# A change to a kernel

A Trainium2 kernel in raw Bass. Each change is traced through the code before it is run; then its result is given, and at the end why.

## The inputs

From the reference program:

~~~python
kernel_name = 'mk_flamingo_gated_d1_seqx_r4_1cbab5'
~~~

The reference program's inputs, by name, type and shape:

~~~text
x: float32 [2, 1024, 256]
ctx_1024: float32 [2, 64, 256]
g_xattn: float32 [1]
g_ffn: float32 [1]
L0_xattn_Wq: float32 [256, 1024]
L0_xattn_Wk: float32 [256, 1024]
L0_xattn_Wv: float32 [256, 1024]
L0_xattn_Wo: float32 [1024, 256]
L0_xattn_bo: float32 [256]
L0_ffn_gate_w: float32 [256, 8]
L0_ffn_w1: float32 [8, 256, 1024]
L0_ffn_b1: float32 [8, 1024]
L0_ffn_w2: float32 [8, 1024, 256]
L0_ffn_b2: float32 [8, 256]
~~~

## The kernel

This version passes the check below. Parts that the changes do not touch are left out, as marked.

~~~python
import concourse.bass as bass
from concourse import mybir
from contextlib import ExitStack
def gated_cross_attention_moe_kernel(nc, x, ctx_tokens, g_xattn, g_ffn, Wq, Wk, Wv, Wo, bo,
                                     gate_w, w1, b1, w2, b2, out):
    f32 = mybir.dt.float32
    f32r = mybir.dt.float32r
    u32 = mybir.dt.uint32
    i32 = mybir.dt.int32
    ALU = mybir.AluOpType
    ACT = mybir.ActivationFunctionType
    AX = mybir.AxisListType.X
    ds = bass.ds
    P = 128
    B, S, D = x.shape
# ... lines 16 to 19 left out
    E, _, F = w1.shape
    TOP = 2
    NT = B * S // P
    TB = S // P
    KD = D // P
    NP = HD // P
    NF = F // P
    HM = H * M
    CH = 512
    NCH = S // CH
    BANK = 512
    NQ = B * TOP
    SCALE = DH ** -0.5
    EPS = 1e-5
    LEAD, LAG = 2, 3
# ... lines 35 to 45 left out
    xt = place("xt", [P, NT, D])
# ... lines 47 to 50 left out
    stats1 = place("stats1", [P, NT, 6])
    stats2 = stats1
    mean1 = place("mean1", [P, NT])
    rstd1 = place("rstd1", [P, NT])
    mean2 = place("mean2", [P, NT])
    rstd2 = place("rstd2", [P, NT])
    ve = place("ve", [P, TB])
    dm = place("dm", [P, TB])
    nu = place("nu", [P, TB])
    half_bits = place("half_bits", [P, TB], i32)
# ... lines 61 to 75 left out
    swt = place("swt", [P, NQ])
# ... lines 77 to 90 left out
    stage_w1 = [place("stage_w1_0", [P, KD, F], at=first2)]
    stage_w2 = [place("stage_w2_0", [P, NF, D], at=first2)]
    w1_hi = [place("w1_hi_0", [P, KD, F], f32r, at=first2)]
    w1_lo = [place("w1_lo_0", [P, KD, F], f32r, at=first2)]
    w2_hi = [place("w2_hi_0", [P, NF, D], f32r, at=first2)]
    w2_lo = [place("w2_lo_0", [P, NF, D], f32r, at=first2)]
# ... lines 97 to 100 left out
    yb = place("yb", [P, 2, D], at=first3)
# ... lines 102 to 116 left out
    w1_hi.append(place("w1_hi_1", [P, KD, F], f32r, at=second2))
    w1_lo.append(place("w1_lo_1", [P, KD, F], f32r, at=second2))
    w2_hi.append(place("w2_hi_1", [P, NF, D], f32r, at=second2))
    w2_lo.append(place("w2_lo_1", [P, NF, D], f32r, at=second2))
# ... lines 121 to 124 left out
    def as_f32(ap):
        return ap.bitcast(f32)
    stack = ExitStack()
    with stack:
        ps = stack.enter_context(nc.psum_tensor("ps", [P, 8, BANK], f32))
        def sem(name):
            return stack.enter_context(nc.semaphore(name))
        ld_ctx, ld_wk, ld_wq, ld_wv, ld_wo = (sem("ld_" + n) for n in ("ctx", "wk", "wq", "wv", "wo"))
        ld_x = [sem(f"ld_x_{b}") for b in range(B)]
        ld_small, ld_b12 = sem("ld_small"), sem("ld_b12")
        ident_ready, zeros_ready, rows_ready = sem("ident_ready"), sem("zeros_ready"), sem("rows_ready")
        tanh_done, tgbo_ready = sem("tanh_done"), sem("tgbo_ready")
        grp_done, grp_act, grp_dve = sem("grp_done"), sem("grp_act"), sem("grp_dve")
        grp_hi = sem("grp_hi")
        stats_done, ln_step = sem("stats_done"), sem("ln_step")
        ln_ready, xc_ready = sem("ln_ready"), sem("xc_ready")
        xn_ready, xT_done, xhi_ready, xlo_ready = (
            sem(n) for n in ("xn_ready", "xT_done", "xhi_ready", "xlo_ready"))
        scores_done, head_done, max_done, sub_done, exp_done, sum_done, recip_done, mul_done = (
            sem(n) for n in ("scores_done", "head_done", "max_done", "sub_done", "exp_done", "sum_done",
                             "recip_done", "mul_done"))
        pT_done, phi_ready, plo_ready, out_done, x1a_done, x1_done = (
            sem(n) for n in ("pT_done", "phi_ready", "plo_ready", "out_done", "x1a_done", "x1_done"))
        y_ready, yT_done, yhi_ready, ylo_ready = (
            sem(n) for n in ("y_ready", "yT_done", "yhi_ready", "ylo_ready"))
# ... lines 150 to 160 stand in the diff
                  + [("A", i) for i in range(8)] + [("vT", i) for i in range(2)]
                  + [("VW", i) for i in range(8)])
        number = {g: n for n, g in enumerate(groups)}
        EARLY = number[("vT", 0)]
        GRP_BANK = {g: n % 8 if n < EARLY else 4 + (n - EARLY) % 3 for n, g in enumerate(groups)}
# ... lines 166 to 173 left out
        def wait_group_read(eng, kind, i):
            who, n = reader[(kind, i)]
            eng.wait_ge(grp_act if who == "act" else grp_dve, n)
        LOGITS = [0, 6]
        STEPS = list(range(-LEAD, NT + LAG))
        Y_FROM = TB + LAG + 1
# ... lines 180 to 186 stand in the diff
                if s < LOOP0:
                    step(s, s % 2)
            with eng.Fori(0, (LOOP1 - LOOP0) // 2) as i:
                step(LOOP0 + i * 2, 0)
                step(LOOP0 + 1 + i * 2, 1)
            for s in STEPS:
                if s >= LOOP1:
                    if s == Y_FROM:
# ... lines 195 to 200 stand in the diff
        def active(t):
            return not isinstance(t, int) or 0 <= t < NT
        def wait_pos(eng, s, v):
            if not isinstance(v, int) or v > 0:
                eng.wait_ge(s, v)
        block = stack.enter_context(nc.Block())
        @block.sync
        def _(sp):
            def load_x(b):
                sp.dma_start(xt[:, b * TB:(b + 1) * TB, :],
                             xf[b * S:(b + 1) * S, :].rearrange("(t p) d -> p t d", p=P)).then_inc(ld_x[b], 16)
            sp.dma_start(ctx_sb[:, :], ctx_tokens.rearrange("b m d -> (b m) d")).then_inc(ld_ctx, 16)
            sp.dma_start(wk_sb[:, :, :], Wk.rearrange("(k p) n -> p k n", p=P)).then_inc(ld_wk, 16)
            sp.dma_start(wq_sb[:, :, :], Wq.rearrange("(k p) n -> p k n", p=P)).then_inc(ld_wq, 16)
            load_x(0)
            sp.dma_start(wv_sb[:, :, :], Wv.rearrange("(k p) n -> p k n", p=P)).then_inc(ld_wv, 16)
            sp.dma_start(wo_sb[:, :, :], Wo.rearrange("(k p) n -> p k n", p=P)).then_inc(ld_wo, 16)
            load_x(1)
            sp.wait_ge(grp_done, len(groups))
            sp.dma_start(b1_sb[:, :], b1).then_inc(ld_b12, 16)
            sp.dma_start(b2_sb[:, :], b2).then_inc(ld_b12, 16)
            for q in range(NQ):
                b, slot = q // TOP, q % TOP
# ... lines 224 to 236 stand in the diff
                             xt[:, ds(i * 2, 2), :]).then_inc(stored, 16)
            sp.wait_ge(stored, 16 * (NT // 2))
        @block.gpsimd
        def _(pool):
            nc.gpsimd.memset(ident[:, :], 0.0).then_inc(zeros_ready, 1)
# ... lines 242 to 247 left out
            for e in range(E):
                last = nc.gpsimd.memset(iota_row[:, e:e + 1], float(e))
            last.then_inc(rows_ready, 1)
            def step(s, par):
                t = s - 1
                if active(t):
# ... lines 254 to 256 left out
                    nc.gpsimd.tensor_tensor(pr, pr, rs[:, q, :].unsqueeze(2).broadcast_to([P, H, M]),
                                            ALU.mult).then_inc(mul_done, 1)
                t = s + LEAD
                if active(t):
                    wait_pos(pool, xT_done, t - 1)
                    tile = xt[:, ds(t, 1), :].rearrange("p o d -> p (o d)")
                    nc.gpsimd.tensor_tensor(xn[:, par, :], tile, mean1[:, ds(t, 1)].broadcast_to([P, D]),
                                            ALU.subtract).then_inc(xc_ready, 1)
                    pool.wait_ge(xc_ready, t + 1)
                    nc.gpsimd.tensor_tensor(xn[:, par, :], xn[:, par, :], rstd1[:, ds(t, 1)].broadcast_to([P, D]),
# ... lines 267 to 272 stand in the diff
            act.dma_start(gg[:, 1:2], g_ffn.rearrange("(o n) -> o n", o=1).broadcast_to([P, 1])).then_inc(ld_small, 16)
            act.dma_start(bo_row[:, :], bo.rearrange("(o n) -> o n", o=1)).then_inc(ld_small, 16)
            act.dma_start(gate_sb[:, :, :], gate_w.rearrange("(k p) e -> p k e", p=P)).then_inc(ld_small, 16)
            def y_high(t, bank, c0, until):
                act.wait_ge(yT_done, until)
                for k in range(KD):
                    last = nc.scalar.activation(yT_hi[:, k, t * P:(t + 1) * P],
                                                ps[:, bank, c0 + k * P:c0 + (k + 1) * P],
                                                ACT.Copy, accum_out=ysum[:, k, t:t + 1])
                last.then_inc(yhi_ready, 1)
            def route(b):
                act.wait_ge(route_sub, b + 1)
                nc.scalar.activation(row[:, 2, :], row[:, 1, :], ACT.Exp).then_inc(route_exp, 1)
            def group(kind, i):
                n = number[(kind, i)]
                bank = ps[:, GRP_BANK[(kind, i)], :]
                if kind in ("kT", "vT") and i % 2 == 0:
# ... lines 290 to 292 left out
                    for h in range(2):
                        r = slice(h * DH, (h + 1) * DH)
                        last = nc.scalar.activation(
                            dst[r, 4 * i:4 * i + 4, :, h * M:(h + 1) * M],
                            bank[r, :].rearrange("p (m b j) -> p m b j", m=4, b=B), ACT.Copy,
                            scale=SCALE if kind == "kT" else 1.0)
                    last.then_inc(grp_act, 1)
                if kind == "wqT" and i % 2 == 0:
                    act.wait_ge(grp_done, n + 1)
                    nc.scalar.activation(wqT[:, 2 * i:2 * i + 2, :],
                                         bank.rearrange("p (m c) -> p m c", m=2), ACT.Copy).then_inc(grp_act, 1)
                if kind == "A":
# ... lines 305 to 307 left out
                    nc.scalar.activation(dst, bank.rearrange("p (m b x) -> p m b x", m=2, b=B),
                                         ACT.Copy).then_inc(grp_hi, 1)
                if kind == "VW":
                    act.wait_ge(grp_done, n + 1)
                    nc.scalar.activation(vw[:, 2 * i:2 * i + 2, 0:D], bank.rearrange("p (m n) -> p m n", m=2),
                                         ACT.Copy, scale=tg[:, 0:1]).then_inc(grp_hi, 1)
# ... lines 314 to 317 left out
            def value_groups():
# ... lines 319 to 321 left out
            def step(s, par):
                t = s - 2
                if active(t):
                    for half in range(2):
                        act.wait_ge(pT_done, 2 * t + half + 1)
                        if half == 0:
                            wait_pos(act, out_done, t - 1)
                        nc.scalar.activation(pT_hi[:, par, 4 * half:4 * half + 4, :],
                                             ps[:, 4 + half, :].rearrange("p (m i) -> p m i", m=4),
                                             ACT.Copy).then_inc(phi_ready, 1)
                for y in norm_tiles(s):
                    y_high(y, 7, y % 2 * D, norm_tiles(s)[-1] + 1)
# ... lines 334 to 339 left out
                if active(t):
# ... lines 341 to 343 left out
                    nc.scalar.activation(xT_hi[:, q, :, :], ps[:, 7, 0:D].rearrange("p (k i) -> p k i", k=KD),
                                         ACT.Copy).then_inc(xhi_ready, 1)
                t = s
                if active(t):
                    act.wait_ge(max_done, t + 1)
                    wait_pos(act, pT_done, 2 * (t - 1))
                    for h in range(H // 2, H):
                        c0 = h * M
                        last = nc.scalar.activation(sx[:, par, c0:c0 + M], ps[:, 2 * par + 1, c0 - BANK:c0 - BANK + M],
                                                    ACT.Exp, bias=mx[:, par, h:h + 1],
# ... lines 354 to 367 stand in the diff
                    if b > 0:
                        act.wait_ge(oTT_done, (b - 1) * (TB // 2) + (c + 1) * (TB // 2 // NCH))
                    for d in range(KD):
                        nc.scalar.activation(oT[:, d, c * CH:(c + 1) * CH], ps[:, 2 * c + d, :], ACT.Identity,
                                             bias=b2sel[:, b, d:d + 1]).then_inc(oT_ready, 1)
            act.sem_inc(gelu_done, FREE_BANKS)
            for q in range(NQ):
                b, slot = q // TOP, q % TOP
                if slot == 0 and b > 0:
# ... lines 377 to 383 stand in the diff
                        act.wait_ge(hlo_ready, n + 1)
                        nc.scalar.activation(gel[:, f % 2, :], ps[:, 4 + f % 2, :], ACT.Gelu,
                                             bias=b1sel[:, b, f, slot:slot + 1]).then_inc(gelu_done, 1)
                        if q + 1 < NQ:
# ... lines 388 to 399 stand in the diff
            ln = [0]
            def link(ins):
# ... lines 402 to 435 stand in the diff
                if kind == "ctxT":
                    dve.wait_ge(grp_done, n + 1)
                    nc.vector.tensor_copy(ctxT[:, :, :], bank[:, 0:D].rearrange("p (k i) -> p k i", k=KD)).then_inc(grp_dve, 1)
                if kind in ("kT", "vT") and i % 2 == 1:
# ... lines 440 to 442 left out
                    for h in range(2):
                        r = slice(h * DH, (h + 1) * DH)
                        last = nc.vector.tensor_scalar(
                            dst[r, 4 * i:4 * i + 4, :, h * M:(h + 1) * M],
                            bank[r, :].rearrange("p (m b j) -> p m b j", m=4, b=B),
                            SCALE if kind == "kT" else 1.0, None, ALU.mult)
# ... lines 449 to 453 left out
                if kind == "A" and i == 3:
                    x_stats(0)
                if kind == "A":
# ... lines 457 to 460 left out
                    nc.vector.tensor_tensor(view[1], bank.rearrange("p (m b x) -> p m b x", m=2, b=B),
                                            as_f32(view[0]), ALU.subtract).then_inc(grp_dve, 1)
                if kind == "VW":
                    dve.wait_ge(grp_hi, 8 + i + 1)
                    nc.vector.scalar_tensor_tensor(vw[:, 2 * i:2 * i + 2, D:2 * D],
                                                   bank.rearrange("p (m n) -> p m n", m=2), tg[:, 0:1],
                                                   as_f32(vw[:, 2 * i:2 * i + 2, 0:D]), ALU.mult,
                                                   ALU.subtract).then_inc(grp_dve, 1)
            for g in groups[:EARLY]:
                group(*g)
            def value_groups():
                dve.wait_ge(tanh_done, 1)
                nc.vector.tensor_scalar(bo_parts[:, 0:D], bo_row[:, :], tg[0:1, 0:1], None, ALU.mult).then_inc(tgbo_ready, 1)
                dve.wait_ge(tgbo_ready, 1)
                nc.vector.scalar_tensor_tensor(bo_parts[:, D:2 * D], bo_row[:, :], tg[0:1, 0:1],
# ... lines 476 to 482 stand in the diff
                t = s - LAG
                if active(t):
                    tile = xt[:, ds(t, 1), :].rearrange("p o d -> p (o d)")
                    dve.wait_ge(out_done, t + 1)
                    nc.vector.tensor_tensor(tile, ps[:, 6, D:2 * D], tile, ALU.add).then_inc(x1a_done, 1)
                    dve.wait_ge(x1a_done, t + 1)
                    nc.vector.tensor_tensor(tile, ps[:, 6, 0:D], tile, ALU.add).then_inc(x1_done, 1)
                    dve.wait_ge(x1_done, t + 1)
                    nc.vector.bn_stats(stats2[:, ds(t, 1), :].rearrange("p o s -> p (o s)"), tile).then_inc(stats_done, 1)
                t = s - 2
                if active(t):
                    for half in range(2):
                        dve.wait_ge(phi_ready, 2 * t + half + 1)
                        nc.vector.tensor_tensor(pT_lo[:, par, 4 * half:4 * half + 4, :],
                                                ps[:, 4 + half, :].rearrange("p (m i) -> p m i", m=4),
                                                as_f32(pT_hi[:, par, 4 * half:4 * half + 4, :]),
                                                ALU.subtract).then_inc(plo_ready, 1)
                t = s - 1
                if active(t):
                    q = (par - 1) % 2
                    dve.wait_ge(exp_done, t + 1)
                    nc.vector.tensor_reduce(sm[:, q, 0:H // 2], sx[:, q, 0:BANK].rearrange("p (h m) -> p h m", m=M),
                                            AX, ALU.add).then_inc(sum_done, 1)
# ... lines 506 to 509 left out
                for y in norm_tiles(s):
                    y_low(y, 7, y % 2 * D, norm_tiles(s)[-1] + 1)
# ... lines 512 to 517 left out
                if active(t):
                    q = (par + 1) % 2
                    dve.wait_ge(xhi_ready, t + 1)
                    nc.vector.tensor_tensor(xT_lo[:, q, :, :], ps[:, 7, 0:D].rearrange("p (k i) -> p k i", k=KD),
                                            as_f32(xT_hi[:, q, :, :]), ALU.subtract).then_inc(xlo_ready, 1)
                t = s
                if active(t):
                    dve.wait_ge(max_done, t + 1)
                    wait_pos(dve, pT_done, 2 * (t - 1))
                    nc.vector.tensor_tensor(sx[:, par, 0:BANK].rearrange("p (h m) -> p h m", m=M),
                                            sc[:, 0:H // 2, :],
# ... lines 529 to 534 stand in the diff
                wait_pos(dve, yT_done, done)
                nc.vector.tensor_scalar(yb[:, t % 2, :], xt[:, t, :], mean2[:, t:t + 1], rstd2[:, t:t + 1],
                                        ALU.subtract, ALU.mult).then_inc(y_ready, 1)
            def y_low(t, bank, c0, until):
                dve.wait_ge(yhi_ready, until)
                nc.vector.tensor_tensor(yT_lo[:, :, t * P:(t + 1) * P],
                                        ps[:, bank, c0:c0 + D].rearrange("p (k i) -> p k i", k=KD),
                                        as_f32(yT_hi[:, :, t * P:(t + 1) * P]), ALU.subtract).then_inc(ylo_ready, 1)
            def norm_begins():
                dve.wait_ge(stats_done, NT + TB)
# ... lines 545 to 564 stand in the diff
                link(nc.vector.reciprocal(row[:, 8, 0:1], row[:, 7, 0:1]))
                link(nc.vector.tensor_scalar(row[:, 9, 0:TOP], row[:, 4, 0:TOP], row[:, 8, 0:1], None, ALU.mult))
                link(nc.vector.tensor_scalar(row[:, 13, 0:TOP], row[:, 9, 0:TOP], tg[0:1, 1:2], None, ALU.mult))
                for slot in range(TOP):
                    last = nc.vector.tensor_scalar(hot[:, slot, :], iota_row[:, :], row[:, 6, slot:slot + 1],
                                                   None, ALU.is_equal)
                link(last)
                link(nc.vector.tensor_scalar(hot[:, TOP, :], hot[:, 0, :], row[:, 13, 0:1], None, ALU.mult))
                nc.vector.scalar_tensor_tensor(hot[:, TOP, :], hot[:, 1, :], row[:, 13, 1:2], hot[:, TOP, :],
                                               ALU.mult, ALU.add).then_inc(hot_ready, 1)
            def route_read(b):
                dve.wait_ge(hotT_done, b + 1)
                nc.vector.tensor_copy(hotT[:, :], ps[0:E, LOGITS[b], 16:16 + TOP + 1]).then_inc(hotT_ready, 1)
                dve.wait_ge(sel_done, b + 1)
                sel = ps[:, LOGITS[b] + 1, :]
                nc.vector.tensor_copy(b1sel[:, b, :, :], sel[:, 0:NF * TOP].rearrange("p (f q) -> p f q", q=TOP))
# ... lines 581 to 603 stand in the diff
                nc.vector.tensor_tensor(tiles, ps[:, 6 + pair % 2, :].rearrange("p (t d) -> p t d", t=2), tiles,
                                        ALU.add).then_inc(x2_done, 1)
# ... lines 606 to 612 stand in the diff
                        dve.wait_ge(w2_done, n + 1)
                        nc.vector.tensor_copy(h_hi[:, f % 4, :], gel[:, f % 2, :]).then_inc(hhi_ready, 1)
                        dve.wait_ge(hhi_ready, n + 1)
                        nc.vector.tensor_tensor(h_lo[:, f % 4, :], gel[:, f % 2, :], as_f32(h_hi[:, f % 4, :]),
# ... lines 617 to 632 stand in the diff
                    second_residual(0)
                    second_residual(1)
            for pair in range(2, NT // 2):
                second_residual(pair)
        @block.tensor
        def _(pe):
            mm = nc.tensor.matmul
# ... lines 640 to 687 left out
            def value_groups():
                for g in groups[EARLY:]:
                    group(*g)
            def step(s, par):
                t = s - 2
                if active(t):
                    pe.wait_ge(mul_done, t + 1)
                    for half in range(2):
                        wait_pos(pe, plo_ready, 2 * t + half - 1)
# ... lines 697 to 701 left out
                for y in norm_tiles(s):
                    pe.wait_ge(xlo_ready, min(s + 1, NT))
                    y_transpose(y, 7, y % 2 * D)
                t = s
                if active(t):
                    pe.wait_ge(xlo_ready, t + 1)
# ... lines 708 to 717 left out
                if active(t):
                    q = (par + 1) % 2
                    pe.wait_ge(xn_ready, t + 1)
                    wait_pos(pe, xlo_ready, t)
                    if len(norm_tiles(s)):
                        pe.wait_ge(ylo_ready, norm_tiles(s)[-1] + 1)
# ... lines 724 to 727 left out
                if active(t):
                    wait_pos(pe, x1_done, t)
# ... lines 730 to 733 left out
                    for m in range(NP):
                        if m % 4 == 0:
                            pe.wait_ge(plo_ready, 2 * t + m // 4 + 1)
                        mm(ps[:, 6, :], pT_hi[:, par, m, :], vw[:, ds(bm + m, 1), :].rearrange("p o n -> p (o n)"),
                           start=False, stop=False)
                        last = mm(ps[:, 6, 0:D], pT_lo[:, par, m, :],
                                  vw[:, ds(bm + m, 1), 0:D].rearrange("p o n -> p (o n)"),
                                  start=False, stop=(m == NP - 1))
                    last.then_inc(out_done, 1)
            def y_transpose(t, bank, c0):
                pe.wait_ge(y_ready, t + 1)
                for k in range(KD):
                    last = nc.tensor.transpose(ps[:, bank, c0 + k * P:c0 + (k + 1) * P],
                                               yb[:, t % 2, k * P:(k + 1) * P], ident[:, :])
                last.then_inc(yT_done, 1)
            def route(b):
                pe.wait_ge(rep_ready, b + 1)
                for k in range(KD):
                    last = mm(ps[0:1, LOGITS[b], 0:E], rep[:, k, b:b + 1], gate_sb[:, k, :],
                              start=(k == 0), stop=(k == KD - 1))
                last.then_inc(logits_done, 1)
            def route_select(b):
                pe.wait_ge(hot_ready, b + 1)
                for r in range(TOP + 1):
                    last = mm(ps[0:E, LOGITS[b], 16 + r:17 + r], hot[:, r, :], ones_row[0:1, 0:1],
                              start=True, stop=True)
                last.then_inc(hotT_done, 1)
                pe.wait_ge(hotT_ready, b + 1)
                pe.wait_ge(ld_b12, 32)
                sel = ps[:, LOGITS[b] + 1, :]
                for f in range(NF):
                    mm(sel[:, f * TOP:(f + 1) * TOP], b1_sb[:, f * P:(f + 1) * P], hotT[:, 0:TOP], start=True, stop=True)
                for k in range(KD):
                    mm(sel[:, 32 + k:33 + k], b2_sb[:, k * P:(k + 1) * P], hotT[:, TOP:TOP + 1], start=True, stop=True)
                mm(sel[:, 64:64 + TOP], ones_row[:, :], row[:, 13, 0:TOP], start=True, stop=True).then_inc(sel_done, 1)
            def route_first():
                pe.wait_ge(sub_done, NT - 1)
# ... lines 771 to 789 stand in the diff
                slot, n = q % TOP, (c + q * NCH) * NF + f
                tok = (c + q // TOP * NCH) * CH
                pe.wait_ge(gelu_done, n + 1)
                for k in range(KD):
                    hi, lo = (w[slot][:, k, f * P:(f + 1) * P] for w in (w1_hi, w1_lo))
                    last = three(ps[:, 4 + f % 2, :], hi, lo, yT_hi[:, k, ds(tok, CH)], yT_lo[:, k, ds(tok, CH)],
                                 k == 0, k == KD - 1)
                last.then_inc(h_done, 1)
            def second_layer(q, c, f):
                slot, n = q % TOP, (c + q * NCH) * NF + f
                if f == 0 and q >= TOP:
                    pe.wait_ge(oT_ready, q // TOP * NCH * KD)
                pe.wait_ge(hlo_ready, n + 1 + FREE_GELS)
                for d in range(KD):
                    hi, lo = (w[slot][:, f, d * P:(d + 1) * P] for w in (w2_hi, w2_lo))
                    acc = ps[:, ds(c * KD + d, 1), :].rearrange("p o n -> p (o n)")
                    last = three(acc, hi, lo, h_hi[:, f % 4, :], h_lo[:, f % 4, :],
                                 slot == 0 and f == 0, slot == TOP - 1 and f == NF - 1)
                last.then_inc(w2_done, 1)
            def back(pair):
                c = pair // (CH // P // 2)
                pe.wait_ge(oT_ready, (c + 1) * KD)
                if pair >= 2:
                    pe.wait_ge(x2_done, pair - 1)
                for j in range(2 * KD):
                    t0 = (2 * pair + j // KD) * P % S
# ... lines 816 to 831 stand in the diff
                    back(0)
                    back(1)
            for pair in range(2, NT // 2):
                back(pair)
# ... lines 836 to 854 left out
~~~

## The check

Each version is built for the chip and then run in the instruction-level simulator with its race detector on. The run must end, and the outputs must be finite and agree with the reference within bounds. A version can fail by a data race, a semaphore race, a deadlock, NaN or inf, wrong values, a read of memory that it has not written, or a refusal by the build. The simulator fills memory that was never written with NaN and refuses most reads of bytes that still belong to an earlier tile.

## Change 1, to the kernel above

~~~diff
--- before.py
+++ after.py
@@ -150,11 +150,24 @@
         rep_ready, logits_done, route_step, route_sub, route_exp, idx_ready, hot_ready, hotT_done, hotT_ready, sel_done, sel_ready = (
             sem(n) for n in ("rep_ready", "logits_done", "route_step", "route_sub", "route_exp", "idx_ready", "hot_ready",
                              "hotT_done", "hotT_ready", "sel_done", "sel_ready"))
-        staged = [sem("staged_0"), sem("staged_1")]
+        staged_w1 = [sem("staged_w1_0"), sem("staged_w1_1")]
+        staged_w2 = [sem("staged_w2_0"), sem("staged_w2_1")]
         w_hi_done, w_lo_done = sem("w_hi_done"), sem("w_lo_done")
         h_done, gelu_done, hhi_ready, hlo_ready, w2_done = (
             sem(n) for n in ("h_done", "gelu_done", "hhi_ready", "hlo_ready", "w2_done"))
         FREE_BANKS, FREE_GELS, FREE_SPLITS = 2, 2, 4
+        PIECES0 = 4
+        Y1_FROM = 5
+        MEANS_AT, LOGITS_AT, PROBS_AT, SELECT_AT = 9, 10, 11, 12
+        def y1_tiles(n):
+            return range(TB + 2 * (n - Y1_FROM), TB + 2 * (n - Y1_FROM) + 2) if Y1_FROM <= n < Y1_FROM + TB // 2 else ()
+        def over_chunks(eng, q, body):
+            if q == 0:
+                for c in range(NCH):
+                    body(c)
+            else:
+                with eng.Fori(0, NCH) as c:
+                    body(c)
         oT_ready, oTT_done, x2_done, stored = (
             sem(n) for n in ("oT_ready", "oTT_done", "x2_done", "stored"))
         groups = ([("ctxT", 0)] + [("kT", i) for i in range(2)] + [("wqT", i) for i in range(4)]
@@ -180,7 +193,8 @@
         ROUTE_AT = Y_FROM + TB // 2
         LOOP0, LOOP1 = LAG + 1, Y_FROM
         assert (LOOP1 - LOOP0) % 2 == 0 and ROUTE_AT == NT
-        def run_steps(eng, step, value_groups=lambda: None, norm_begins=lambda: None, route=lambda: None):
+        def run_steps(eng, step, value_groups=lambda: None, norm_begins=lambda: None, route=lambda: None,
+                      before_last=lambda s: None):
             for s in STEPS:
                 if s == 1:
                     value_groups()
@@ -195,6 +209,8 @@
                         norm_begins()
                     if s == ROUTE_AT:
                         route()
+                    if s > ROUTE_AT:
+                        before_last(s)
                     step(s, s % 2)
         def norm_tiles(s):
             return range(2 * (s - Y_FROM), 2 * (s - Y_FROM) + 2) if isinstance(s, int) and Y_FROM <= s < ROUTE_AT else ()
@@ -224,13 +240,13 @@
                 if q < TOP:
                     sp.wait_ge(*((x1_done, 1) if slot == 0 else (out_done, NT)))
                 else:
-                    sp.wait_ge(w_lo_done, 2 + 2 * NCH * NF * (q - TOP))
+                    sp.wait_ge(w_lo_done, PIECES0 + 2 * NCH * NF * (q - TOP))
                 sp.wait_ge(idx_ready, b + 1)
                 e = sp.value_load(idx[0:1, b, slot:slot + 1], min_val=0, max_val=E - 1)
                 sp.dma_start(stage_w1[slot][:, :, :],
-                             w1[ds(e, 1), :, :].rearrange("o (k p) n -> p (o k) n", p=P)).then_inc(staged[slot], 16)
+                             w1[ds(e, 1), :, :].rearrange("o (k p) n -> p (o k) n", p=P)).then_inc(staged_w1[slot], 16)
                 sp.dma_start(stage_w2[slot][:, :, :],
-                             w2[ds(e, 1), :, :].rearrange("o (k p) n -> p (o k) n", p=P)).then_inc(staged[slot], 16)
+                             w2[ds(e, 1), :, :].rearrange("o (k p) n -> p (o k) n", p=P)).then_inc(staged_w2[slot], 16)
             with sp.Fori(0, NT // 2) as i:
                 sp.wait_ge(x2_done, i + 1)
                 sp.dma_start(out[ds(i * 2 * P, 2 * P), :].rearrange("(t p) d -> p t d", p=P),
@@ -267,6 +283,14 @@
                                             ALU.mult).then_inc(xn_ready, 1)
             pool.wait_ge(ln_ready, 1)
             run_steps(pool, step)
+            pool.wait_ge(ln_ready, 3)
+            for t in range(TB, NT):
+                pool.wait_ge(yT_done, t - 1)
+                nc.gpsimd.tensor_tensor(yb[:, t % 2, :], xt[:, t, :], mean2[:, t:t + 1].broadcast_to([P, D]),
+                                        ALU.subtract).then_inc(xc_ready, 1)
+                pool.wait_ge(xc_ready, NT + t - TB + 1)
+                nc.gpsimd.tensor_tensor(yb[:, t % 2, :], yb[:, t % 2, :], rstd2[:, t:t + 1].broadcast_to([P, D]),
+                                        ALU.mult).then_inc(y_ready, 1)
         @block.scalar
         def _(act):
             act.dma_start(gg[:, 0:1], g_xattn.rearrange("(o n) -> o n", o=1).broadcast_to([P, 1])).then_inc(ld_small, 16)
@@ -354,14 +378,16 @@
                                                     accum_out=sm[:, par, h:h + 1])
                     last.then_inc(head_done, 1)
             run_steps(act, step, value_groups, route=lambda: route(0))
-            act.wait_ge(staged[0], 32)
+            act.wait_ge(staged_w1[0], 16)
+            for half in range(2):
+                cols = slice(half * F // 2, (half + 1) * F // 2)
+                nc.scalar.activation(w1_hi[0][:, :, cols], stage_w1[0][:, :, cols], ACT.Copy).then_inc(w_hi_done, 1)
+            act.wait_ge(staged_w2[0], 16)
             act.wait_ge(sel_ready, 1)
-            nc.scalar.activation(w1_hi[0][:, :, :], stage_w1[0][:, :, :], ACT.Copy).then_inc(w_hi_done, 1)
-            nc.scalar.activation(w2_hi[0][:, :, :], stage_w2[0][:, :, :], ACT.Copy,
-                                 scale=swt[:, 0:1]).then_inc(w_hi_done, 1)
-            for t in range(TB, NT):
-                y_high(t, 6 + t % 2, 0, t + 1)
-            route(1)
+            for half in range(2):
+                rows = slice(half * NF // 2, (half + 1) * NF // 2)
+                nc.scalar.activation(w2_hi[0][:, rows, :], stage_w2[0][:, rows, :], ACT.Copy,
+                                     scale=swt[:, 0:1]).then_inc(w_hi_done, 1)
             def finish(b, chunks):
                 act.wait_ge(w2_done, (b + 1) * TOP * NCH * NF + FREE_SPLITS)
                 for c in chunks:
@@ -377,7 +403,7 @@
                     finish(b - 1, range(NCH))
                 if slot == TOP - 1 and b + 1 < B:
                     act.wait_ge(sel_ready, b + 2)
-                with act.Fori(0, NCH) as c:
+                def chunk(c):
                     for f in range(NF):
                         n = (c + q * NCH) * NF + f
                         act.wait_ge(h_done, n + 1)
@@ -388,12 +414,19 @@
                             nxt = 1 - slot
                             if f == 0:
                                 act.wait_ge(w2_done, q * NCH * NF + FREE_SPLITS)
-                                act.wait_ge(staged[nxt], ((q + 1) // TOP + 1) * 32)
+                                act.wait_ge(staged_w1[nxt], ((q + 1) // TOP + 1) * 16)
+                                act.wait_ge(staged_w2[nxt], ((q + 1) // TOP + 1) * 16)
                             nc.scalar.activation(w1_hi[nxt][:, ds(c, 1), f * P:(f + 1) * P],
                                                  stage_w1[nxt][:, ds(c, 1), f * P:(f + 1) * P],
                                                  ACT.Copy).then_inc(w_hi_done, 1)
                             nc.scalar.activation(w2_hi[nxt][:, f, ds(c * P, P)], stage_w2[nxt][:, f, ds(c * P, P)],
                                                  ACT.Copy, scale=swt[:, q + 1:q + 2]).then_inc(w_hi_done, 1)
+                        if q == 0:
+                            for t in y1_tiles(n):
+                                y_high(t, 6 + t % 2, 0, t + 1)
+                            if n == PROBS_AT:
+                                route(1)
+                over_chunks(act, q, chunk)
             finish(B - 1, range(NCH))
         @block.vector
         def _(dve):
@@ -402,34 +435,38 @@
                 ln[0] += 1
                 ins.then_inc(ln_step, 1)
                 dve.wait_ge(ln_step, ln[0])
-            def norm(b, mean, rstd):
+            def norm(b, mean, rstd, parts=range(4)):
                 tiles = slice(b * TB, (b + 1) * TB)
                 me, ce, mo, co = (stats1[:, tiles, i] for i in (1, 2, 4, 5))
                 m, r = mean[:, tiles], rstd[:, tiles]
                 tt, ts, stt = nc.vector.tensor_tensor, nc.vector.tensor_scalar, nc.vector.scalar_tensor_tensor
-                tt(dm[:, :], me, mo, ALU.subtract)
-                tt(m, me, mo, ALU.add)
-                link(tt(ve[:, :], ce, co, ALU.add))
-                ts(m, m, 0.5, None, ALU.mult)
-                tt(dm[:, :], dm[:, :], dm[:, :], ALU.mult)
-                link(ts(ve[:, :], ve[:, :], 1.0 / D, EPS, ALU.mult, ALU.add))
-                link(stt(ve[:, :], dm[:, :], 0.25, ve[:, :], ALU.mult, ALU.add))
-                link(ts(half_bits[:, :], ve[:, :].bitcast(i32), 1, None, ALU.arith_shift_right))
-                link(ts(r.bitcast(i32), half_bits[:, :], -1.0, float(0x5F3759DF), ALU.mult, ALU.add))
-                for _ in range(3):
-                    link(stt(nu[:, :], ve[:, :], -0.5, r, ALU.mult, ALU.mult))
-                    link(tt(nu[:, :], nu[:, :], r, ALU.mult))
-                    link(stt(r, nu[:, :], 1.5, r, ALU.add, ALU.mult))
-            def x_stats(b):
-                dve.wait_ge(ld_x[b], 16)
-                with dve.Fori(0, TB // 4) as i:
-                    for j in range(4):
-                        t = i * 4 + (b * TB + j)
-                        nc.vector.bn_stats(stats1[:, ds(t, 1), :].rearrange("p o s -> p (o s)"),
-                                           xt[:, ds(t, 1), :].rearrange("p o d -> p (o d)")).then_inc(stats_done, 1)
-                dve.wait_ge(stats_done, (b + 1) * TB)
-                norm(b, mean1, rstd1)
-                dve.sem_inc(ln_ready, 1)
+                if 0 in parts:
+                    tt(dm[:, :], me, mo, ALU.subtract)
+                    tt(m, me, mo, ALU.add)
+                    link(tt(ve[:, :], ce, co, ALU.add))
+                    ts(m, m, 0.5, None, ALU.mult)
+                    tt(dm[:, :], dm[:, :], dm[:, :], ALU.mult)
+                    link(ts(ve[:, :], ve[:, :], 1.0 / D, EPS, ALU.mult, ALU.add))
+                    link(stt(ve[:, :], dm[:, :], 0.25, ve[:, :], ALU.mult, ALU.add))
+                    link(ts(half_bits[:, :], ve[:, :].bitcast(i32), 1, None, ALU.arith_shift_right))
+                    link(ts(r.bitcast(i32), half_bits[:, :], -1.0, float(0x5F3759DF), ALU.mult, ALU.add))
+                for part in (1, 2, 3):
+                    if part in parts:
+                        link(stt(nu[:, :], ve[:, :], -0.5, r, ALU.mult, ALU.mult))
+                        link(tt(nu[:, :], nu[:, :], r, ALU.mult))
+                        link(stt(r, nu[:, :], 1.5, r, ALU.add, ALU.mult))
+            def x_stats(b, parts=range(4)):
+                if 0 in parts:
+                    dve.wait_ge(ld_x[b], 16)
+                    with dve.Fori(0, TB // 4) as i:
+                        for j in range(4):
+                            t = i * 4 + (b * TB + j)
+                            nc.vector.bn_stats(stats1[:, ds(t, 1), :].rearrange("p o s -> p (o s)"),
+                                               xt[:, ds(t, 1), :].rearrange("p o d -> p (o d)")).then_inc(stats_done, 1)
+                    dve.wait_ge(stats_done, (b + 1) * TB)
+                norm(b, mean1, rstd1, parts)
+                if 3 in parts:
+                    dve.sem_inc(ln_ready, 1)
             def group(kind, i):
                 n = number[(kind, i)]
                 bank = ps[:, GRP_BANK[(kind, i)], :]
@@ -476,7 +513,6 @@
                                                as_f32(bo_parts[:, 0:D]), ALU.mult, ALU.subtract).then_inc(tgbo_ready, 1)
                 dve.wait_ge(rows_ready, 1)
                 nc.vector.tensor_copy(one_r[:, :], ones_row[:, :]).then_inc(tgbo_ready, 1)
-                x_stats(1)
                 for g in groups[EARLY:]:
                     group(*g)
             def step(s, par):
@@ -529,6 +565,8 @@
                                             mx[:, par, 0:H // 2].unsqueeze(2).broadcast_to([P, H // 2, M]),
                                             ALU.add).then_inc(sub_done, 1)
                 if isinstance(s, int):
+                    if 1 <= s <= 3:
+                        x_stats(1, [range(2), (2,), (3,)][s - 1])
                     for y in norm_tiles(s + 1):
                         y_tile(y, 2 * (s + 1 - Y_FROM))
             def y_tile(t, done):
@@ -545,20 +583,23 @@
                 norm(0, mean2, rstd2)
                 for y in norm_tiles(Y_FROM):
                     y_tile(y, 0)
-            def route(b):
+            def route_means(b):
                 link(nc.vector.tensor_reduce(rep[:, :, b:b + 1], ysum[:, :, b * TB:(b + 1) * TB], AX, ALU.add))
                 nc.vector.tensor_scalar(rep[:, :, b:b + 1], rep[:, :, b:b + 1], 1.0 / S, None,
                                         ALU.mult).then_inc(rep_ready, 1)
+            def route_max(b):
                 dve.wait_ge(logits_done, b + 1)
                 lg = ps[0:1, LOGITS[b], 0:E]
                 link(nc.vector.tensor_reduce(row[:, 10, 0:1], lg, AX, ALU.max))
                 nc.vector.tensor_scalar(row[:, 1, :], lg, row[:, 10, 0:1], None, ALU.subtract).then_inc(route_sub, 1)
+            def route_probs(b):
                 dve.wait_ge(route_exp, b + 1)
                 link(nc.vector.tensor_reduce(row[:, 11, 0:1], row[:, 2, :], AX, ALU.add))
                 link(nc.vector.reciprocal(row[:, 12, 0:1], row[:, 11, 0:1]))
                 link(nc.vector.tensor_scalar(row[:, 3, :], row[:, 2, :], row[:, 12, 0:1], None, ALU.mult))
                 link(nc.vector.max(row[:, 4, :], row[:, 3, :]))
                 nc.vector.max_index(idx[:, b, :], row[:, 4, :], row[:, 3, :]).then_inc(idx_ready, 1)
+            def route_shares(b):
                 link(nc.vector.tensor_tensor(row[:, 7, 0:1], row[:, 4, 0:1], row[:, 4, 1:2], ALU.add))
                 dve.wait_ge(idx_ready, b + 1)
                 nc.vector.tensor_copy(row[:, 6, :], idx[:, b, :])
@@ -581,23 +622,43 @@
                 nc.vector.tensor_copy(b2sel[:, b, :], sel[:, 32:32 + KD])
                 link(nc.vector.tensor_copy(swt[:, b * TOP:(b + 1) * TOP], sel[:, 64:64 + TOP]))
                 dve.sem_inc(sel_ready, 1)
-            run_steps(dve, step, value_groups, norm_begins, lambda: route(0))
-            route_read(0)
-            dve.wait_ge(stats_done, 2 * NT)
-            norm(1, mean2, rstd2)
-            y_tile(TB, TB)
-            y_tile(TB + 1, TB)
-            dve.wait_ge(w_hi_done, 1)
-            nc.vector.tensor_tensor(w1_lo[0][:, :, :], stage_w1[0][:, :, :], as_f32(w1_hi[0][:, :, :]),
-                                    ALU.subtract).then_inc(w_lo_done, 1)
-            dve.wait_ge(w_hi_done, 2)
-            nc.vector.scalar_tensor_tensor(w2_lo[0][:, :, :], stage_w2[0][:, :, :], swt[:, 0:1],
-                                           as_f32(w2_hi[0][:, :, :]), ALU.mult, ALU.subtract).then_inc(w_lo_done, 1)
-            for t in range(TB, NT):
-                if t + 2 < NT:
-                    y_tile(t + 2, t + 1)
-                y_low(t, 6 + t % 2, 0, t + 1)
-            route(1)
+            def route_first():
+                route_means(0)
+                route_max(0)
+                route_probs(0)
+                route_shares(0)
+            def before_last(s):
+                if s == NT + LAG - 1:
+                    route_read(0)
+                    for half in range(2):
+                        cols = slice(half * F // 2, (half + 1) * F // 2)
+                        dve.wait_ge(w_hi_done, half + 1)
+                        nc.vector.tensor_tensor(w1_lo[0][:, :, cols], stage_w1[0][:, :, cols],
+                                                as_f32(w1_hi[0][:, :, cols]), ALU.subtract).then_inc(w_lo_done, 1)
+            run_steps(dve, step, value_groups, norm_begins, route_first, before_last)
+            for half in range(2):
+                rows = slice(half * NF // 2, (half + 1) * NF // 2)
+                dve.wait_ge(w_hi_done, 2 + half + 1)
+                nc.vector.scalar_tensor_tensor(w2_lo[0][:, rows, :], stage_w2[0][:, rows, :], swt[:, 0:1],
+                                               as_f32(w2_hi[0][:, rows, :]), ALU.mult,
+                                               ALU.subtract).then_inc(w_lo_done, 1)
+            def along_expert_0(n):
+                if n < 4:
+                    if n == 0:
+                        dve.wait_ge(stats_done, 2 * NT)
+                    norm(1, mean2, rstd2, (n,))
+                if n == 3:
+                    dve.sem_inc(ln_ready, 1)
+                for t in y1_tiles(n):
+                    y_low(t, 6 + t % 2, 0, t + 1)
+                if n == MEANS_AT:
+                    route_means(1)
+                if n == LOGITS_AT:
+                    route_max(1)
+                if n == PROBS_AT:
+                    route_probs(1)
+                if n == SELECT_AT:
+                    route_shares(1)
             def second_residual(pair):
                 tiles = xt[:, 2 * pair:2 * pair + 2, :]
                 dve.wait_ge(oTT_done, pair + 1)
@@ -606,7 +667,7 @@
             dve.sem_inc(hlo_ready, FREE_GELS)
             for q in range(NQ):
                 b, slot = q // TOP, q % TOP
-                with dve.Fori(0, NCH) as c:
+                def chunk(c):
                     for f in range(NF):
                         n = (c + q * NCH) * NF + f
                         dve.wait_ge(gelu_done, n + 1 + FREE_BANKS)
@@ -617,16 +678,19 @@
                                                 ALU.subtract).then_inc(hlo_ready, 1)
                         if q + 1 < NQ:
                             nxt = 1 - slot
-                            dve.wait_ge(w_hi_done, n * 2 + 3)
+                            dve.wait_ge(w_hi_done, PIECES0 + n * 2 + 1)
                             nc.vector.tensor_tensor(w1_lo[nxt][:, ds(c, 1), f * P:(f + 1) * P],
                                                     stage_w1[nxt][:, ds(c, 1), f * P:(f + 1) * P],
                                                     as_f32(w1_hi[nxt][:, ds(c, 1), f * P:(f + 1) * P]),
                                                     ALU.subtract).then_inc(w_lo_done, 1)
-                            dve.wait_ge(w_hi_done, n * 2 + 4)
+                            dve.wait_ge(w_hi_done, PIECES0 + n * 2 + 2)
                             nc.vector.scalar_tensor_tensor(w2_lo[nxt][:, f, ds(c * P, P)],
                                                            stage_w2[nxt][:, f, ds(c * P, P)], swt[:, q + 1:q + 2],
                                                            as_f32(w2_hi[nxt][:, f, ds(c * P, P)]), ALU.mult,
                                                            ALU.subtract).then_inc(w_lo_done, 1)
+                        if q == 0:
+                            along_expert_0(n)
+                over_chunks(dve, q, chunk)
                 if q == 0:
                     route_read(1)
                 if q == TOP:
@@ -771,19 +835,13 @@
                 pe.wait_ge(head_done, NT - 1)
                 pe.wait_ge(ylo_ready, TB)
                 route(0)
-            run_steps(pe, step, value_groups, route=route_first)
-            route_select(0)
-            pe.wait_ge(x1_done, NT)
-            pe.wait_ge(xlo_ready, NT)
-            pe.wait_ge(ylo_ready, TB)
-            for t in range(TB, NT):
-                if t >= TB + 2:
-                    pe.wait_ge(ylo_ready, t - 1)
-                y_transpose(t, 6 + t % 2, 0)
-            pe.wait_ge(ylo_ready, NT)
-            route(1)
+            def before_last(s):
+                if s == ROUTE_AT + 1:
+                    route_select(0)
+            run_steps(pe, step, value_groups, route=route_first, before_last=before_last)
             pe.wait_ge(sub_done, NT)
             pe.wait_ge(head_done, NT)
+            pe.wait_ge(plo_ready, 2 * NT)
             pe.wait_ge(sel_ready, 1)
             pe.sem_inc(w2_done, FREE_SPLITS)
             def first_layer(q, c, f):
@@ -816,16 +874,36 @@
                     last = nc.tensor.transpose(ps[:, 6 + pair % 2, j * P:(j + 1) * P],
                                                oT[:, j % KD, t0:t0 + P], ident[:, :])
                 last.then_inc(oTT_done, 1)
+            def along_expert_0(n):
+                for t in y1_tiles(n):
+                    if t == TB:
+                        pe.wait_ge(x1_done, NT)
+                        pe.wait_ge(xlo_ready, NT)
+                        pe.wait_ge(ylo_ready, TB)
+                    if t >= TB + 2:
+                        pe.wait_ge(ylo_ready, t - 1)
+                    y_transpose(t, 6 + t % 2, 0)
+                if n == LOGITS_AT:
+                    pe.wait_ge(ylo_ready, NT)
+                    route(1)
             for q in range(NQ):
                 b, slot = q // TOP, q % TOP
-                with pe.Fori(0, NCH) as c:
-                    pe.wait_ge(w_lo_done, q * (2 * NCH * NF) + 2)
+                def chunk(c):
+                    if q > 0:
+                        pe.wait_ge(w_lo_done, q * (2 * NCH * NF) + PIECES0)
                     for f in range(NF):
+                        if q == 0 and c == 0 and f % (NF // 2) == 0:
+                            pe.wait_ge(w_lo_done, f // (NF // 2) + 1)
                         first_layer(q, c, f)
+                        if q == 0:
+                            along_expert_0(c * NF + f)
+                        if q == 0 and c == 0 and f == 2:
+                            pe.wait_ge(w_lo_done, PIECES0)
                         if f >= 2:
                             second_layer(q, c, f - 2)
                     second_layer(q, c, NF - 2)
                     second_layer(q, c, NF - 1)
+                over_chunks(pe, q, chunk)
                 if q == 0:
                     route_select(1)
                 if q == TOP:
~~~

### Trace

1. The diff, in order.
   - `staged` splits into `staged_w1` and `staged_w2`. `PIECES0 = 4`, the `*_AT` constants, `y1_tiles` and `over_chunks` are new.
   - `run_steps` gains `before_last(s)`, called when `s > ROUTE_AT`, before `step`.
   - SP: the weight loads use the two semaphores, and the reuse wait becomes `PIECES0 + 2 * NCH * NF * (q - TOP)`.
   - Pool: after its steps it builds `yb` for tiles TB..NT-1, raising `xc_ready` and `y_ready`.
   - ACT: expert 0's splits are halved, and batch-1 `y_high` and `route(1)` move into the q == 0 chunks.
   - DVE: `norm` and `x_stats` gain `parts`. `x_stats(1)` moves from `value_groups` to steps 1 to 3. `route` splits into four. `route_read(0)` and the w1_lo halves move into `before_last`, and batch-1 work moves into expert 0.
   - PE: `route_select(0)` moves into `before_last`, a wait `plo_ready, 2 * NT` is added, batch-1 transposes move into expert 0, and the `w_lo_done` waits change.

2. Numbers. `ROUTE_AT = Y_FROM + TB // 2 = TB + LAG + 1 + TB // 2`, and the assert sets it equal to NT. With NT = B*TB, B = 2 (only `load_x(0)` and `load_x(1)` exist) and LAG = 3, this gives TB = 8, NT = 16, Y_FROM = 12, S = 1024, NCH = 2. STEPS runs from -2 to 18. `before_last` is called at s = 17 and s = 18.

3. Weight counters. w_hi_done gets four increments from expert 0, then two per n. DVE waits for `PIECES0 + 2n + 1` and `PIECES0 + 2n + 2`: 5 and 6 at n = 0. PE waits for `q * (2*NCH*NF) + PIECES0` w_lo_done, which is the four pieces plus all of the pieces made during earlier experts. PE's q = 0 waits of 1 and 2 cover the w1 column halves in order, and 4 covers w2 before the first `second_layer`. `staged_w1[nxt]` at q = 0 needs 16 and at q = 1 (slot 0) 32, matching one load per slot per batch. The counts agree.

4. Is mean1/rstd1 of batch 1 ready when Pool reads it, with `x_stats(1)` now in DVE steps 1 to 3? Pool's first such tile is t = 8 at s = 6. Earlier in that step Pool multiplies tile 5 by `rs[:, q, :]`, a value DVE makes at its own step 6 under t = s - 1. DVE has by then passed the `link` waits of step 3. The exact Pool wait is in lines 254 to 256, left out, so this closes only as far as the visible data flow shows. stats_done reaches 16 at step 1, before the first stats2 write at step 3 (t = 0). Those bytes are tile 0, not tiles 8 to 15.

5. Pool's batch-1 yb. `pool.wait_ge(yT_done, t - 1)`: slot t%2 last held tile t - 2, whose transpose makes the count t - 1. At t = 8 this needs 7, at t = 15 it needs 14. `xc_ready` had NT increments, so `NT + t - TB + 1` is 17 at t = 8. `ln_ready` reaches 3 at DVE's n = 3, after batch 0's y tiles. Both operands are in SBUF and have the form of the existing xn code, legal for Pool.

6. Batch-1 transposes inside expert 0. `y1_tiles` gives 8, 9 at n = 5 and 14, 15 at n = 8, in banks 6 and 7, while expert 0 uses banks 0 to 3 and 4, 5. At n = 5 PE needs y_ready 9, which follows DVE's n = 3, which follows the gelu for n = 3. PE has issued first layers 0 to 5 by then, so this stretch can proceed if it is reached.

7. Now the moved `route_select(0)`. On PE, `if s == ROUTE_AT + 1: route_select(0)` runs before PE's step 17. It issues the hot transposes and raises hotT_done, then stands at `pe.wait_ge(hotT_ready, b + 1)`, needing 1. Does the producer run before something needs PE's step 17?

8. The increment of hotT_ready is in DVE's `route_read`: `nc.vector.tensor_copy(hotT[:, :], ...).then_inc(hotT_ready, 1)`. The first call is `route_read(0)`, under `if s == NT + LAG - 1`, that is s = 18. So DVE must first finish issuing all of step 17, waits included.

9. DVE's step 17. First t = s - LAG = 14: `dve.wait_ge(out_done, 15)`. PE's output matmuls for tile 14 use `pT_hi[:, par, ...]`, and the line giving their t is left out. Next t = s - 2 = 15, which is active because 15 < NT: `dve.wait_ge(phi_ready, 2 * t + half + 1)` needs 31, then 32.

10. phi_ready 31 comes from ACT's step 17, t = 15, after `act.wait_ge(pT_done, 2 * t + half + 1)`, again 31. pT_done counts PE's transposes of the probabilities. PE handles them in its `step` under `t = s - 2`, after `pe.wait_ge(mul_done, t + 1)`, one half at a time. The transpose lines 697 to 701 are left out, but that block's `plo_ready, 2 * t + half - 1` wait matches the halves of banks 4 and 5. For t = 15 the block runs at s = 17, after `before_last(17)`.

11. Could DVE reach `route_read(0)` by another path? In `run_steps`, `before_last(s)` precedes `step(s, s % 2)`, so DVE's call at 18 follows its step 17. PE's call at 17 precedes PE's step 17. The waits are on in-order queues: PE cannot pass the hotT_ready wait to issue the tile-15 transposes (the Trainium skill says only LDWEIGHTS is pulled ahead and matmuls keep program order). In the old code PE called `route_select(0)` after all steps and DVE called `route_read(0)` after all steps, so step 17 came first on both.

12. The cycle: PE (before step 17) waits for hotT_ready 1 → DVE `route_read(0)` before step 18 → DVE step 17 waits for phi_ready 31 → ACT step 17 waits for pT_done 31 → PE step 17. No seed increment of hotT_ready, phi_ready or pT_done is printed. PE does reach the wait: DVE's route at s = 16 gives hot_ready, and `route_first` on PE needs only sub_done 15, head_done 15 and ylo_ready 8, all produced earlier.

13. Anything sooner? `route_select(0)` writes bank 0 while tile 15's scores sit in banks 2 and 3. Tile 14's readers of banks 0 and 1 are covered by sub_done and head_done at 15. Only the hot columns of bank 0 are written before the stall. No earlier conflict shows.

14. Weighing: the weight counters, yb slots and batch-1 placement close on the printed waits. The cross-wait of step 12 depends on no timing and recurs on every schedule, before any expert matmul. The forecast is a deadlock among PE, DVE and ACT around step 17.

Verdict before the run: it deadlocks (chance of passing: 4 in 100).

### Result

The version deadlocked.

~~~text
DeadlockException: Deadlock detected!
simulate(): machine quiescent with 11 timeline(s) still parked — deadlock:
  Core 0: PE waits for DVE, DVE waits for ACT, ACT waits for PE.
  The program has branches, so an instruction said to be still to come may never run.
  Core 0: PE is stuck at I-3766 (EventSemaphore, just before kernel.py:829): hotT_ready (Sem152) is 0 and must be >= 1. DVE I-1907 (TensorCopy, kernel.py:618) would add 1, but comes 2 instructions after I-1903, where DVE is stuck; 1 more instruction would add to it.
  Core 0: DVE is stuck at I-1903 (TensorTensor, kernel.py:532): phi_ready (Sem135) is 30 and must be >= 31. ACT I-686 (Activation, kernel.py:353) would add 1, but comes 1 instruction after I-685, where ACT is stuck; 1 more instruction would add to it.
  Core 0: ACT is stuck at I-685 (EventSemaphore, just before kernel.py:353): pT_done (Sem134) is 30 and must be >= 31. PE I-3783 (Matmult, kernel.py:763) would add 1, but comes 16 instructions after I-3766, where PE is stuck; 1 more instruction would add to it.
  Core 0: 
~~~

## Trying a fix

Step 12 found this cycle: PE at `hotT_ready` 0 of 1, DVE at `phi_ready` 30 of 31, ACT at `pT_done` 30 of 31; the last line is cut. PE must finish step 17 first. Moving PE's call to DVE's step 18 supplies that without touching DVE's early splits.

~~~diff
--- before.py
+++ after.py
@@ -837,5 +837,5 @@
                 route(0)
             def before_last(s):
-                if s == ROUTE_AT + 1:
+                if s == NT + LAG - 1:
                     route_select(0)
             run_steps(pe, step, value_groups, route=route_first, before_last=before_last)
~~~

PE now issues tile 15's transposes before `route_select(0)`, so ACT and DVE can finish step 17 and DVE reaches `route_read(0)`. No count or allocation changes. Expert 0's interleaved waits close on the printed lines. The remaining risk is a race that the deadlock hid, likely in left-out placements: `w1_hi` is now written before `sel_ready`, and `w1_lo` before tile 15's residual. Chance of passing: 83 in 100.

The patched version passed the check.

The pass confirms that aligning the two calls cures the deadlock in the simulator; the patched version was not run on a chip. "PE must finish step 17 first" is too strong: calling DVE's `route_read(0)` before its step 17 is another candidate. The price is PE's early `route_select(0)`, which likely has no active block left to precede. The pass reported none of the races feared over `w1_hi` and `w1_lo`.

## Why change 1 failed

The printed order of the calls and the message decide it: each engine's queue issues in order, and every increment that would free one of the three lies behind another's wait. Before the change both sides of the handshake stood after `run_steps`, with no step left to block. The Trainium skill calls VectorE and ScalarE queues strict FIFO and lets TensorE pull ahead only weight loads, so a chip would hang too (not run).

The trace in hindsight. The forecast was right, and steps 7 to 12 decided it. One claim in step 12 is false: `route_first` on PE does not need only the three counts named there, because its `route(0)` also waits for `rep_ready` 1. DVE's `route_means(0)` raises that at s = 16, and the message shows that PE reached the `hotT_ready` wait, so the forecast is untouched. Step 10 inferred PE's tile-15 transposes from left-out lines; the message places a `pT_done` increment behind PE's stuck wait, as inferred. Step 9's doubt about tile 14's output matmuls is settled as far as needed: DVE got past that wait and stuck at `phi_ready`. Step 4 closed only partly, on left-out Pool lines; the patched version kept those lines and passed, as it did with the weight counters and batch-1 placement of steps 3, 5 and 6.

To carry over. When a two-way handshake between engines is moved into a software-pipelined step loop, compare the step index at which each side is called. A wait must not depend on an increment that stands, in another engine's queue, behind a wait that needs, directly or through further engines, work which the first engine issues only after its own wait. Here the first wait stood before PE's step 17 and the increment behind DVE's step 17.
